# A change to a kernel

A Trainium2 kernel in raw Bass. Each change is traced through the code before it is run; then its result is given, and at the end why.

## The inputs

From the reference program:

~~~python
kernel_name = 'mk_macaron_d1_jaxref_r8_ca2da3'
_drawn_inputs = setup_inputs
def setup_inputs(seed: int=0):
    np.random.seed(seed)
    _w = jnp.asarray
    def _L0_attn_setup():
        import jax, jax.numpy as jnp
        import numpy as np
        HEADS = 16
        def _split_heads(t, h):
            b, y, hd = t.shape
            d = hd // h
            return t.reshape(b, y, h, d).transpose(0, 2, 1, 3).reshape(b * h, y, d)
        def _merge_heads(t, b, h):
            bh, y, d = t.shape
            return t.reshape(b, h, y, d).transpose(0, 2, 1, 3).reshape(b, y, h * d)
        key = jax.random.key(seed)
        ks = jax.random.split(key, 5)
        B, S, D = (8, 512, 128)
        scale = 1.0 / np.sqrt(D)
        x = jax.random.normal(ks[0], (B, S, D), dtype=jnp.float32)
        Wq = jax.random.normal(ks[1], (D, D), dtype=jnp.float32) * scale
        Wk = jax.random.normal(ks[2], (D, D), dtype=jnp.float32) * scale
        Wv = jax.random.normal(ks[3], (D, D), dtype=jnp.float32) * scale
        Wo = jax.random.normal(ks[4], (D, D), dtype=jnp.float32) * scale
        return {'x': x, 'Wq': Wq, 'Wk': Wk, 'Wv': Wv, 'Wo': Wo}
    _L0_attn_in = _L0_attn_setup()
    def _L0_ffn_setup():
        import jax, jax.numpy as jnp
        import numpy as np
        B, S, DIM = (4, 256, 128)
        E, K, HID = (8, 2, 512)
        key = jax.random.key(seed)
        ks = jax.random.split(key, 8)
        init = lambda k, sh: jax.random.normal(k, sh, jnp.float32) * 0.02
        return {'x': jax.random.normal(ks[0], (B, S, DIM), jnp.float32), 'gate_w': init(ks[1], (DIM, E)), 'gate_b': jnp.zeros((E,), jnp.float32), 'w1': init(ks[2], (E, DIM, HID)), 'b1': jnp.zeros((E, HID), jnp.float32), 'w2': init(ks[3], (E, HID, DIM)), 'b2': jnp.zeros((E, DIM), jnp.float32), 'ws1': init(ks[4], (DIM, HID)), 'bs1': jnp.zeros((HID,), jnp.float32), 'ws2': init(ks[5], (HID, DIM)), 'bs2': jnp.zeros((DIM,), jnp.float32)}
    _L0_ffn_in = _L0_ffn_setup()
    _d = {'L0_attn_x': _L0_attn_in['x'], 'L0_attn_Wq': _L0_attn_in['Wq'], 'L0_attn_Wk': _L0_attn_in['Wk'], 'L0_attn_Wv': _L0_attn_in['Wv'], 'L0_attn_Wo': _L0_attn_in['Wo'], 'L0_ffn_gate_w': _L0_ffn_in['gate_w'], 'L0_ffn_gate_b': _L0_ffn_in['gate_b'], 'L0_ffn_w1': _L0_ffn_in['w1'], 'L0_ffn_b1': _L0_ffn_in['b1'], 'L0_ffn_w2': _L0_ffn_in['w2'], 'L0_ffn_b2': _L0_ffn_in['b2'], 'L0_ffn_ws1': _L0_ffn_in['ws1'], 'L0_ffn_bs1': _L0_ffn_in['bs1'], 'L0_ffn_ws2': _L0_ffn_in['ws2'], 'L0_ffn_bs2': _L0_ffn_in['bs2']}
    _x0 = _d['L0_attn_x']
    _d['L0_attn_x'] = jax.random.normal(jax.random.fold_in(jax.random.key(seed), 1), (32, 256, 128), dtype=_x0.dtype)
    del _x0
    return _d
def setup_inputs(seed=0):
    import zlib
    import numpy as np
    out = dict(_drawn_inputs(seed))
    spreads = {'L0_ffn_gate_b': (0.0, 0.1),
     'L0_ffn_b1': (0.0, 0.416),
     'L0_ffn_b2': (0.0, 0.1),
     'L0_ffn_bs1': (0.0, 0.317),
     'L0_ffn_bs2': (0.0, 0.1)}
    factors = {}
    for name, (base, spread) in spreads.items():
        noise = np.random.default_rng([zlib.crc32(name.encode()), seed]).standard_normal(out[name].shape)
        drawn = base * np.exp(spread * noise) if base else spread * noise
        out[name] = jnp.asarray(drawn.astype(out[name].dtype))
    for name, factor in factors.items():
        out[name] = (out[name] * factor).astype(out[name].dtype)
    return out
~~~

## The kernel

This version passes the check below. Parts that the changes do not touch are left out, as marked.

~~~python
from contextlib import ExitStack
import numpy as np
import concourse.bass as bass
from concourse import mybir
F32 = mybir.dt.float32
BF16 = mybir.dt.bfloat16
I32 = mybir.dt.int32
ALU = mybir.AluOpType
ACT = mybir.ActivationFunctionType
AX = mybir.AxisListType
P = 128
HEAD = 8
EPS = 1e-5
BIG = 3.0e38
TILES = 8
HALF = TILES // 2
SEQS = TILES // 2
CHUNK = TILES * P
BT = 4
BLOCK = BT * P
STEPS = 8
RING = 4
AHEAD = 5
# ... lines 24 to 28 left out
def macaron_block(nc, x, wq, wk, wv, wo, gate_w, gate_b, w1, b1, w2, b2, ws1, bs1, ws2, bs2, out):
    batch, seq, dim = x.shape
    experts, _, hidden = w1.shape
    HC = hidden // P
    NX = experts + 1
# ... lines 34 to 37 left out
    per_group = chunks // groups
    gtok = tokens // groups
    SHARED = gtok // BLOCK
    ROUTED = (2 * gtok - experts) // BLOCK + experts
    NB = per_group * STEPS
    LATE = (0, 0, 0, 2)
    ROUTED_AT = [NB - ROUTED - late for late in LATE]
# ... lines 45 to 49 left out
    SROW = DUMMY + BLOCK
    NR = SROW + gtok
    NE = 4 * NB + 8
    K2 = 2 * TILES
    E_BASE = float(np.exp(1.0))
    EXP_BASE = float(np.exp(1.0 / np.sqrt(HEAD)))
    with ExitStack() as ctx:
# ... lines 57 to 113 left out
        first = sb("first", [P, TILES])
        oh = sb("oh", [P, 2, TILES, experts])
        assign = sb("assign", [P, TILES, experts], BF16)
        asum = sb("asum", [P, experts], BF16)
        arow = sb("arow", [P, experts])
# ... lines 119 to 134 left out
        gram = sb("gram", [P, SEQS, P])
# ... lines 136 to 168 left out
        c1 = psum("c1", [P, SEQS, P])
        xload = [sem(f"xload{i}") for i in range(per_group + 1)]
        wload = [sem(f"wload{i}") for i in range(2)]
        w_hi, w_lo = sem("w_hi"), sem("w_lo")
# ... lines 173 to 186 left out
        gate_done, assign_ready, rank_done = sem("gate_done"), sem("assign_ready"), sem("rank_done")
        dlog_ready, edl_ready, idx_ready = sem("dlog_ready"), sem("edl_ready"), sem("idx_ready")
        scattered, shared_stored = [[sem(f"{what}{i}") for i in range(2)] for what in ("scattered", "shared_stored")]
# ... lines 190 to 198 left out
        def norm_count(L, s, which):
            if L < 2:
                return s + L * per_group
# ... lines 202 to 212 stand in the diff
                return dict(tail, combine0=5, combine1=6, combine2=6, stats0=7, norm0=8, gram=8, ga=9, scores=10, turn0a=9,
                            turn0b=10, soft1=10, soft2=12, ct=13, weff=13, out=14, stats1=14, norm1=15, turn1=15, split=15,
# ... lines 215 to 221 stand in the diff
            at = plan(L, s)
            halves = [[] for _ in range(2 * STEPS)]
            for name, part in parts:
                if name in at:
# ... lines 226 to 238 stand in the diff
        def parity(L, s):
            return (s + 1) % 2 if L == 0 else 0
        def wait_apart(eng, sem, value):
# ... lines 242 to 248 stand in the diff
        def first_buffer(L):
            return (L * per_group) - 2
        def buffer_free(eng, sems, per_stage, L, s):
            if L == 0:
                if s >= 2:
                    eng.wait_ge(sems[parity(L, s)], per_stage + (0 if parity(L, s) else 16))
            else:
                eng.wait_ge(sems[0], s * per_stage + (first_buffer(L) * per_stage + 16))
        block = ctx.enter_context(nc.Block())
        @block.sync
        def _(sp):
# ... lines 260 to 262 left out
            sp.sem_inc(shared_stored[0], 16)
            def load_x(c):
                sp.dma_start(X[:, c * TILES:(c + 1) * TILES, :].rearrange("p (b j) d -> p b j d", b=SEQS),
                             x_v[c]).then_inc(xload[min(c, per_group)], 16)
            def load_expert(n):
                e = SH if n == 0 else n - 1
                if n >= 2:
                    sp.wait_ge(w_lo, 2 * (n - 1))
                sp.dma_start(wst[:, n % 2, 0, :], ws1 if e == SH else w1[e]).then_inc(wload[n % 2], 16)
                sp.dma_start(wst[:, n % 2, 1, :].rearrange("p (j d) -> p j d", j=HC),
                             (ws2 if e == SH else w2[e]).rearrange("(j p) d -> p j d", p=P)).then_inc(wload[n % 2], 16)
            def store_shared(L, s):
                wait_apart(sp, split_lo, s + (L * per_group + 1))
                row = s * CHUNK + ((L * NR) + SROW)
                sp.dma_start(xbuf[bass.ds(row, CHUNK), :].rearrange("(p t) d -> p t d", t=TILES),
                             xhl[:, parity(L, s), :, :]).then_inc(shared_stored[parity(L, s)], 16)
# ... lines 279 to 290 left out
            def pad_slots(L):
                sp.wait_ge(table_ready, L + 1)
                for e in range(experts):
                    row = look_up(sp, padrow, e, 4 * NR - BLOCK)
                    sp.dma_start(xbuf[bass.ds(row, BLOCK), :].rearrange("(p j) d -> p j d", j=BT), zero[:, :, :])\
                        .then_inc(padded, 16)
                sp.wait_ge(padded, 16 * experts * (L + 1))
            def fetch_shared(L, s):
                row = s * CHUNK
                if isinstance(s, int) and row >= (SHARED - LATE[L - 2]) * BLOCK:
                    row += (NB - SHARED) * BLOCK
# ... lines 302 to 311 left out
            for c in range(per_group):
                load_x(c)
                if c == 0:
# ... lines 315 to 319 left out
                    sp.dma_start(b1row[experts * HC:NX * HC, :], bs1.rearrange("(j p) -> j p", p=P)).then_inc(aload, 16)
                    sp.dma_start(b2row[0:experts, :], b2).then_inc(aload, 16)
                    sp.dma_start(b2row[experts:NX, :], bs2.rearrange("(a d) -> a d", a=1)).then_inc(aload, 16)
            load_expert(0)
            load_expert(1)
            for c in range(per_group, chunks):
                load_x(c)
            sp.wait_ge(const_ready, 1)
# ... lines 328 to 334 stand in the diff
                        load_expert(n + 2)
                if s == 1:
                    for i in range(2):
                        sp.wait_ge(shared_stored[i], 16 + (0 if i else 16))
                    sp.wait_ge(const_ready, 2)
# ... lines 340 to 354 stand in the diff
                for u in range(STEPS):
                    n = s * STEPS + ((L - 1) * NB + u)
                    if L >= 2 and first and u == 1:
# ... lines 358 to 376 stand in the diff
                sp.wait_ge(y_stored[t], 16 * (NB // RING * 4 + 1))
            for s in range(per_group):
# ... lines 379 to 383 left out
            for t in range(RING):
                sp.wait_ge(block_in[t], 16 * (NB // RING * 4 + 1 + (t < AHEAD - RING)))
        @block.gpsimd
        def _(pool):
# ... lines 388 to 402 left out
            put(pool.memset(asum[:, :], 0.0))
            put(pool.memset(rtab[:, :], DUMMY))
            put(pool.iota(rev[:, :], [[-1, experts]], base=experts, channel_multiplier=0, allow_small_or_imprecise_dtypes=True))
            put(pool.iota(ecap[:, :], [[CAP, experts]], base=0, channel_multiplier=0, allow_small_or_imprecise_dtypes=True))
            put(pool.iota(nidx[:, :], [[1, RT]], base=0, channel_multiplier=0, allow_small_or_imprecise_dtypes=True))
            pool.wait_ge(pool_order, order[0])
            for g in range(4):
                early = SHARED - LATE[g]
                put(pool.iota(rtab[:, g * NB:g * NB + early], [[BLOCK, early]], base=g * NR + SROW, channel_multiplier=0))
                if LATE[g]:
                    put(pool.iota(rtab[:, (g + 1) * NB - LATE[g]:(g + 1) * NB], [[BLOCK, LATE[g]]],
                                  base=g * NR + SROW + early * BLOCK, channel_multiplier=0))
            for m in (idf, idb):
                put(pool.affine_select(out=m[:, :], in_=m[:, :], compare_op=ALU.not_equal, fill=1.0, base=0,
                                       pattern=[[-1, P]], channel_multiplier=1))
            put(pool.affine_select(out=upper[:, :], in_=upper[:, :], compare_op=ALU.is_ge, fill=1.0, base=0,
                                   pattern=[[-1, P]], channel_multiplier=1))
            put(pool.affine_select(out=tri[:, :, :], in_=tri[:, :, :], compare_op=ALU.is_ge, fill=0.0, base=0,
                                   pattern=[[1, experts], [-1, experts]], channel_multiplier=0))
            mk = mask[:, :].rearrange("p (k i) -> p k i", i=HEAD)
            put(pool.affine_select(out=mk, in_=mk, compare_op=ALU.is_ge, fill=0.0, base=0,
                                   pattern=[[-HEAD, P // HEAD], [0, HEAD]], channel_multiplier=1))
            pool.wait_ge(pool_order, order[0])
            pool.affine_select(out=mk, in_=mk, compare_op=ALU.is_ge, fill=0.0, base=HEAD - 1,
                               pattern=[[HEAD, P // HEAD], [0, HEAD]], channel_multiplier=-1).then_inc(const_ready, 1)
            pool.dma_start(xbuf[DUMMY:DUMMY + BLOCK, :].rearrange("(p j) d -> p j d", j=BT), zero[:, :, :]).then_inc(scattered[0], 16)
            pool.sem_inc(combined, FREE)
            def root(n):
                pool.wait_ge(var_ready, n + 1)
                pool.tensor_tensor(rstd[:, :], ve[:, :], mhalf[:, :], ALU.pow).then_inc(rstd_ready, 1)
            def gate_exp(r):
                pool.wait_ge(dlog_ready, r + 1)
                pool.tensor_tensor(edl[:, :], ebase[:, :], dlog[:, :], ALU.pow).then_inc(edl_ready, 1)
# ... lines 436 to 439 left out
            def scatter(r, par, rows=range(K2)):
                if rows[0] == 0:
                    pool.wait_ge(split_lo, r + 1)
                    wait_apart(pool, idx_ready, r + 1)
                for a in rows:
                    pool.indirect_dma_start(xbuf[:, :], bass.IndirectOffsetOnAxis(idx[:, par, a:a + 1], 0),
                                            xhl[:, par, a % TILES, :], None).then_inc(scattered[par], 16)
            def gather(L, s, par=0, rows=range(K2)):
# ... lines 448 to 453 left out
                    wait_apart(pool, gidx_ready, k + 1)
                for a in rows:
# ... lines 456 to 470 stand in the diff
                pool.wait_ge(table_ready, L - 1)
                for t in range(RING):
                    late = 1 if t >= RING - LATE[L - 2] else 0
                    pool.wait_ge(y_stored[t], 16 * (NB // RING * (L - 1) + 1 - late))
# ... lines 475 to 482 stand in the diff
                head_exp((L - 2) * per_group)
                gather(L, 1, 0, part(0, 1))
                root(norm_count(L, 0, 1))
                gather(L, 1, 0, part(1, 8))
# ... lines 487 to 497 stand in the diff
                    if not last:
                        gather(L, s + 1, 0, part(1, 8))
                with pool.Fori(1, per_group - 1) as s:
                    rest(s, False)
                rest(per_group - 1, True)
            scatter(4 * per_group - 1, 0)
            gate_exp(4 * per_group - 1)
            outputs_stored(4)
            with pool.Fori(0, per_group) as s:
# ... lines 507 to 510 left out
            pool.wait_ge(scattered[0], 16 + 16 * K2 * first_buffer(4))
        @block.tensor
        def _(pe):
# ... lines 514 to 517 left out
            pe.transpose(c0[:, 3, 0:NX * HC], b1row[:, :], idf[0:NX * HC, 0:NX * HC])
            pe.transpose(c0[:, 3, NX * HC:NX * HC + NX], b2row[:, :], idf[0:NX, 0:NX]).then_inc(wT_ready, 1)
            pe.wait_ge(wT_sb, 5)
            def turn_half(n, h, bank=None):
# ... lines 522 to 524 left out
                for t in range(HALF):
                    last = pe.transpose((bank or c0)[:, t, :], xn[:, h * HALF + t, :], idf[:, :])
                last.then_inc(xn_turned, 1)
            def turn_both(n):
                turn_half(n, 0)
                turn_half(n, 1, c1)
            def gate(n, r):
                pe.wait_ge(xnT_ready, n * 2 + 2)
                for t in range(TILES):
                    last = pe.matmul(c1[:, 0, t * experts:(t + 1) * experts], xnT[:, t * P:(t + 1) * P], gw[:, :],
                                     start=True, stop=True)
                last.then_inc(gate_done, 1)
            def rank(r):
                pe.wait_ge(assign_ready, r + 1)
# ... lines 539 to 541 left out
                for t in range(1, TILES):
                    last = pe.matmul(o[:, t:, :], onesb[:, :], assign[:, 0:TILES - t, :], start=False, stop=t == TILES - 1)
                last.then_inc(rank_done, 1)
            def count(L):
                pe.wait_ge(sums_ready, L + 1)
                pe.matmul(c1[:, 0, 0:experts], onesb[:, :], asum[:, :], start=True, stop=True).then_inc(count_done, 1)
            def att_gram(n, t):
                pe.wait_ge(xn_ready, n + 1)
                for b in range(SEQS):
                    for j in range(2):
                        v = xn[:, 2 * b + j, :]
                        last = pe.matmul(c1[:, b, :], v, v, start=j == 0, stop=j == 1)
                last.then_inc(gram_done, 1)
            def att_product(ready, t, lhsT, rhs, done):
                pe.wait_ge(ready, t + 1)
                for b in range(SEQS):
                    last = pe.matmul(c1[:, b, :], lhsT[:, b, :], rhs, start=True, stop=True)
                last.then_inc(done, 1)
            def att_out(n, t):
                pe.wait_ge(weff_sb, t + 1)
                pe.wait_ge(xnT_ready, n * 2 + 2)
                for h, bank in enumerate((c0, c1)):
                    for a in range(HALF):
                        tile = h * HALF + a
                        last = pe.matmul(bank[:, a, :], xnT[:, tile * P:(tile + 1) * P], weff[:, tile // 2, :],
                                         start=True, stop=True)
                    last.then_inc(att_done, 1)
            def turn_block(n, slot, landed):
                pe.wait_ge(block_in[slot], landed)
                pe.wait_ge(xT_ready, n + FREE)
                for h in range(2):
                    for j in range(BT):
                        last = pe.transpose(tps[:, h, j, :], xin[:, slot, j, h * P:(h + 1) * P], idb[:, :])
                last.then_inc(turned, 1)
# ... lines 576 to 587 left out
            def turn_y(n, u):
                pe.wait_ge(yT_ready, n + (1 + FREE))
                pe.wait_ge(y_ready, n + FREE)
                for t in range(BT):
                    last = pe.transpose(yps[:, t, :], yT[:, u % 2, t * P:(t + 1) * P], idf[:, :])
                last.then_inc(y_turned, 1)
            def down(n, u, e):
                g = u % 2
                pe.wait_ge(yT_ready, n + FREE)
                for j in range(HC):
# ... lines 598 to 603 left out
                    wl = w2l[:, bass.ds(e, 1), j * P:(j + 1) * P].rearrange("p a d -> p (a d)")
                    pe.matmul(ytps[:, :], wh, gh[:, g, j, :], start=j == 0, stop=False)
                    pe.matmul(ytps[:, :], wh, gl[:, g, j, :], start=False, stop=False)
# ... lines 607 to 636 stand in the diff
                    ("turn0a", lambda: turn_half(n0, 0)),
                    ("ga", lambda: att_product(gram_sb, t_, gram, wkT[:, :], a_done)),
# ... lines 639 to 643 left out
                    ("turn1", lambda: turn_both(n1)),
                    ("gate", lambda: gate(n1, s + L * per_group))])
# ... lines 646 to 653 stand in the diff
                    for piece in pieces[2 * u]:
                        piece()
# ... lines 656 to 659 left out
            for L in range(1, 5):
                iterations(pe, L, blocks_and_chunks)
        @block.scalar
        def _(act):
# ... lines 664 to 666 left out
            act.activation(b1t[:, :], c0[:, 3, 0:NX * HC], ACT.Copy).then_inc(wT_sb, 1)
            act.activation(b2t[:, :], c0[:, 3, NX * HC:NX * HC + NX], ACT.Copy).then_inc(wT_sb, 1)
            def weights_high(n):
                e = SH if n == 0 else n - 1
                act.wait_ge(wload[n % 2], 32 * (n // 2 + 1))
                act.activation(w1h[:, e, :], wst[:, n % 2, 0, :], ACT.Copy).then_inc(w_hi, 1)
                act.activation(w2h[:, e, :], wst[:, n % 2, 1, :], ACT.Copy).then_inc(w_hi, 1)
            def split_high(L, s):
                act.wait_ge(xn_ready, norm_count(L, s, 1) + 1)
                buffer_free(act, scattered, 16 * K2, L, s)
                buffer_free(act, shared_stored, 16, L, s)
                act.activation(xhl[:, parity(L, s), :, 0:P], xn[:, :, :], ACT.Copy).then_inc(split_hi, 1)
            def take_xnT(n, h, bank=None):
                act.wait_ge(xn_turned, n * 2 + (h + 2))
                act.activation(xnT[:, h * HALF * P:(h + 1) * HALF * P], (bank or c0)[:, :, :].rearrange("p t d -> p (t d)"), ACT.Copy)\
                    .then_inc(xnT_ready, 1)
            def take(done, t, dst, kept):
                act.wait_ge(done, t + 1)
                act.activation(dst[:, :, :], c1[:, :, :], ACT.Copy).then_inc(kept, 1)
# ... lines 686 to 705 left out
            def hidden_values(n):
                gelus(n, n, (0, 1), SH)
                high(n, n, 0)
                gelus(n, n, (2, 3), SH)
                high(n, n, 1)
            act.sem_inc(xn_turned, 1)
            act.sem_inc(gelu_done, FREE)
# ... lines 713 to 737 stand in the diff
                    ("turn0b", lambda: take_xnT(n0, 1)),
                    ("ct", lambda: take(ct_done, t_, cT, ct_sb)),
                    ("weff", lambda: take(weff_done, t_, weff, weff_sb)),
                    ("turn1", lambda: (take_xnT(n1, 0), take_xnT(n1, 1, c1))),
                    ("split", lambda: split_high(L, s))])
# ... lines 743 to 749 stand in the diff
                    high(n + 2, u + 2, 0)
                    gelus(n + 2, u + 2, (2, 3), e_next)
                    high(n + 2, u + 2, 1)
                    for piece in pieces[2 * u]:
                        piece()
                    take_y(n, u, s * (16 * STEPS // RING) + 16 * ((L - 1) * NB // RING + u // RING + 1))
                    take_yT(n + 1, u + 1, e_down)
                    for piece in pieces[2 * u + 1]:
                        piece()
            for L in range(1, 5):
                iterations(act, L, blocks_and_chunks)
        @block.vector
        def _(dve):
            class Order:
                base, n = 0, 0
            def step(inst):
                Order.n += 1
                inst.then_inc(dve_order, 1)
            def settle():
                dve.wait_ge(dve_order, Order.base + Order.n)
            def weights_low(n):
                e = SH if n == 0 else n - 1
                dve.wait_ge(w_hi, 2 * n + 2)
                dve.tensor_tensor(w1l[:, e, :], wst[:, n % 2, 0, :], w1h[:, e, :], ALU.subtract).then_inc(w_lo, 1)
                dve.tensor_tensor(w2l[:, e, :], wst[:, n % 2, 1, :], w2h[:, e, :], ALU.subtract).then_inc(w_lo, 1)
            def tile_of(c, t):
                return X[:, bass.ds(c * TILES + t, 1), :].rearrange("p a d -> p (a d)")
            def stats(c, n):
                for t in range(TILES):
                    step(dve.bn_stats(st6[:, t, :], tile_of(c, t)))
                wait_apart(dve, dve_order, Order.base + Order.n)
                for t in range(TILES):
                    step(dve.bn_aggr(mv[:, t, :], st6[:, t, :]))
                settle()
                dve.tensor_scalar(ve[:, :], mv[:, :, 1], EPS, None, ALU.add).then_inc(var_ready, 1)
            def normalise(c, n):
                dve.wait_ge(rstd_ready, n + 1)
                dve.wait_ge(xn_turned, n * 2 + 1)
                for t in range(TILES):
                    last = dve.tensor_scalar(xn[:, t, :], tile_of(c, t),
                                             mv[:, t, 0:1], rstd[:, t:t + 1], ALU.subtract, ALU.mult)
                last.then_inc(xn_ready, 1)
            def split_low(L, s):
                par = parity(L, s)
                dve.wait_ge(split_hi, s + (L * per_group + 1))
                dve.tensor_tensor(xhl[:, par, :, P:2 * P], xn[:, :, :], xhl[:, par, :, 0:P], ALU.subtract).then_inc(split_lo, 1)
# ... lines 796 to 799 left out
            def choose(k, src):
                step(dve.reduce_max(m12[:, k, :], src, AX.X))
                settle()
                step(dve.tensor_tensor(cand[:, :, :], src, over_e(m12[:, k, :]), ALU.is_ge))
                settle()
                step(dve.tensor_tensor(cand[:, :, :], cand[:, :, :], over_t(rev[:, :]), ALU.mult))
                settle()
                step(dve.reduce_max(first[:, :], cand[:, :, :], AX.X))
                settle()
                step(dve.tensor_tensor(oh[:, k, :, :], over_t(rev[:, :]), over_e(first[:, :]), ALU.is_equal))
                settle()
            def route(L, s):
                dve.wait_ge(gate_done, s + (L * per_group + 1))
                step(dve.tensor_tensor(lg[:, :, :], c1[:, 0, 0:TILES * experts].rearrange("p (t e) -> p t e", t=TILES),
                                       over_t(gb[:, :]), ALU.add))
                settle()
                choose(0, lg[:, :, :])
                step(dve.scalar_tensor_tensor(lg2[:, :, :], oh[:, 0, :, :], -BIG, lg[:, :, :], ALU.mult, ALU.add))
                settle()
# ... lines 819 to 836 stand in the diff
                settle()
                dve.tensor_scalar(idx[:, parity(L, s), :], here.rearrange("p a k -> p (a k)"), float(L * NR), None, ALU.add)\
                    .then_inc(idx_ready, 1)
            def weights(L, s):
                c = chunk_of(L, s)
                dve.wait_ge(edl_ready, s + (L * per_group + 1))
                step(dve.tensor_scalar(den[:, :], edl[:, :], 1.0, None, ALU.add))
                settle()
                step(dve.reciprocal(rden[:, :], den[:, :]))
                settle()
# ... lines 847 to 849 left out
            TAIL_STEPS = 12 + 5 + 4
            ROUTE_STEPS = 2 * TILES + TAIL_STEPS
            COMBINE_STEPS = 2 * TILES
            ATT_STEPS = 2 * TILES + 6 + 2
            def table(L):
                def bc(ap, n):
                    return ap.unsqueeze(1).to_broadcast([ap.shape[0], n, experts])
                routed = slice(L * NB + ROUTED_AT[L], L * NB + ROUTED_AT[L] + RT)
                dve.wait_ge(count_done, L + 1)
                step(dve.tensor_copy(cnt[:, :], c1[:, 0, 0:experts]))
                step(dve.memset(asum[:, :], 0.0))
                settle()
                step(dve.tensor_scalar(cnt_i[:, :], cnt[:, :], float(BLOCK - 1), None, ALU.add))
                step(dve.tensor_tensor(padf[:, :], cnt[0:1, :], ecap[0:1, :], ALU.add))
                settle()
                step(dve.tensor_scalar(padrow[:, :], padf[:, :], float(L * NR), None, ALU.add))
                step(dve.tensor_scalar(nb_i[:, :], cnt_i[:, :], BLOCK.bit_length() - 1, None, ALU.arith_shift_right))
                settle()
                step(dve.tensor_copy(nb[:, :], nb_i[:, :]))
                settle()
                step(dve.tensor_tensor(cumm[:, :, :], tri[:, :, :], bc(nb[0:1, :], experts), ALU.mult))
                settle()
                step(dve.reduce_sum(cum[:, :], cumm[:, :, :], AX.X))
                settle()
# ... lines 874 to 900 left out
                dve.tensor_tensor(gix[:, g * per_group:(g + 1) * per_group, :].rearrange("p c k -> p (c k)"), allpos, shift[:, :],
                                  ALU.add).then_inc(table_ready, 1)
            TABLE_STEPS = 24
            def note_sums():
                settle()
                dve.tensor_copy(arow[:, 0:1], asum[:, 0:1]).then_inc(sums_ready, 1)
            def combine_choice(L, s, ch, par=0, times=None):
                k = s + (L - 2) * per_group
                c = chunk_of(L, s)
                if ch == 0:
                    dve.wait_ge(gathered[par], (k + 1 if times is None else times) * (16 * K2))
# ... lines 912 to 917 left out
            def combine_shared(L, s):
# ... lines 919 to 922 left out
                dve.scalar_tensor_tensor(xa, ysh[:, :, :], 0.5, xa, ALU.mult, ALU.add).then_inc(combined, 1)
                wait_apart(dve, combined, k + (1 + FREE))
            def att_soft1(t):
                dve.wait_ge(scores_done, t + 1)
                step(dve.tensor_tensor(gm[:, :, :], c1[:, :, :], mask[:, :].unsqueeze(1).to_broadcast([P, SEQS, P]), ALU.mult))
                settle()
                step(dve.reduce_sum(hd[:, :, :], gm[:, :, :].rearrange("p b (k i) -> p b i k", i=HEAD), AX.X))
                settle()
                step(dve.reduce_max(hmx[:, :], hd[:, :, :], AX.X))
                settle()
                dve.tensor_tensor(hd2[:, :, :], hd[:, :, :], hmx[:, :].unsqueeze(2).to_broadcast([P, SEQS, HEAD]), ALU.subtract)\
                    .then_inc(hd_ready, 1)
            def att_soft2(t):
                dve.wait_ge(exp_ready, t + 1)
                step(dve.reduce_sum(hsum[:, :], hex_[:, :, :], AX.X))
                settle()
                step(dve.reciprocal(hrec[:, :], hsum[:, :]))
                settle()
                step(dve.tensor_tensor(hp[:, :, :], hex_[:, :, :], hrec[:, :].unsqueeze(2).to_broadcast([P, SEQS, HEAD]), ALU.mult))
                settle()
                for b in range(SEQS):
                    last = dve.tensor_tensor(prob[:, b, :].rearrange("p (k i) -> p k i", i=HEAD),
                                             mask[:, :].rearrange("p (k i) -> p k i", i=HEAD),
                                             hp[:, b, :].unsqueeze(1).to_broadcast([P, P // HEAD, HEAD]), ALU.mult)
                last.then_inc(prob_ready, 1)
            def att_add(L, s, t):
                c = chunk_of(L, s)
                for h, bank in enumerate((c0, c1)):
                    dve.wait_ge(att_done, t * 2 + (h + 1))
                    xa = X[:, bass.ds(c * TILES + h * HALF, HALF), :]
                    dve.tensor_tensor(xa, bank[:, :, :], xa, ALU.add).then_inc(att_added, 1)
                wait_apart(dve, att_added, t * 2 + 2)
            ATT_STEPS -= 2
# ... lines 956 to 964 left out
                dve.tensor_tensor(gl[:, g, 2:4, :], g32[:, g, 2:4, :], gh[:, g, 2:4, :], ALU.subtract).then_inc(lo_done, 1)
            dve.sem_inc(xT_ready, FREE)
# ... lines 967 to 978 stand in the diff
                    for n in batch(s):
                        weights_low(n)
# ... lines 981 to 1003 stand in the diff
                n0 = norm_count(L, s, 0)
                n1 = norm_count(L, s, 1)
                t_ = s + (L - 2) * per_group
# ... lines 1007 to 1013 stand in the diff
                    ("combine1", lambda: combine_choice(L, s, 1)),
                    ("combine2", lambda: combine_shared(L, s)),
                    ("stats0", lambda: stats(c, n0)),
                    ("count", note_sums),
                    ("table", lambda: table(L - 1)),
                    ("norm0", lambda: normalise(c, n0)),
                    ("soft1", lambda: att_soft1(t_)),
                    ("soft2", lambda: att_soft2(t_)),
                    ("out", lambda: att_add(L, s, t_)),
                    ("stats1", lambda: stats(c, n1)),
                    ("norm1", lambda: normalise(c, n1)),
                    ("split", lambda: split_low(L, s))])
                for u in range(STEPS):
                    n = s * STEPS + ((L - 1) * NB + u)
                    take_xT(n + 3, u + 3)
                    for piece in pieces[2 * u]:
                        piece()
                    split_block(n + 2, u + 2)
                    for piece in pieces[2 * u + 1]:
# ... lines 1033 to 1054 stand in the diff
                combine_choice(5, s, 1, s % 2)
                combine_shared(5, s)
                total += COMBINE_STEPS
# ... lines 1058 to 1075 left out
~~~

## The check

Each version is built for the chip and then run in the instruction-level simulator with its race detector on. The run must end, and the outputs must be finite and agree with the reference within bounds. A version can fail by a data race, a semaphore race, a deadlock, NaN or inf, wrong values, a read of memory that it has not written, or a refusal by the build. The simulator fills memory that was never written with NaN and refuses most reads of bytes that still belong to an earlier tile.

## Change 1, to the kernel above

~~~diff
--- before.py
+++ after.py
@@ -202,11 +202,13 @@
             return s * 2 + (2 * per_group + (L - 2) * 2 * per_group + which)
         def plan(L, s):
             first = isinstance(s, int)
+            if L == 1 and first:
+                return dict(last_norm=0, last_turn=1, last_split=1, last_gate=2, route=3, rank=4, take_ranks=5, slots=5,
+                            weights=6, count=6, table=7, stats1=9, norm1=11, turn1=13, split=14, gate=15)
             if L == 1:
-                return dict(stats1=0, norm1=2, turn1=4, gate=6, route=7, rank=9, split=10, slots=11, weights=13)
+                return dict(route=0, rank=1, stats1=1, take_ranks=2, slots=2, norm1=3, weights=4, turn1=5, gate=7, split=10)
             if first:
-                tail = dict(route=0, rank=1, slots=2, weights=5) if L > 2 else {}
-                tail.update(count=3, table=4)
+                tail = dict(route=0, rank=1, take_ranks=2, slots=2, weights=5, count=3, table=4)
                 if L == 4:
                     tail.update(weights=10)
                     return dict(tail, combine0=11, combine1=12, combine2=13)
@@ -215,7 +217,7 @@
                             gate=15)
             if L == 4:
                 return dict(combine0=11, combine1=12, combine2=13)
-            return dict(route=0, rank=1, combine0=1, slots=2, combine1=2, combine2=3, stats0=3, weights=4, norm0=4, gram=5,
+            return dict(route=0, rank=1, combine0=1, take_ranks=2, slots=5, combine1=2, combine2=3, stats0=3, weights=6, norm0=4, gram=5,
                         ga=6, scores=7, turn0a=7, turn0b=8, soft1=7, soft2=9, ct=10, weff=11, out=12, stats1=12, norm1=13,
                         turn1=14, split=14, gate=15)
         def place(L, s, parts):
@@ -226,13 +228,10 @@
                     halves[at[name]].append(part)
             return halves
         def tail_of(L, s):
-            if L == 1:
-                return L, s
             return (L - 1, per_group - 1) if isinstance(s, int) else (L, s - 1)
         def iterations(eng, L, body):
-            if L > 1:
-                body(L, 0)
-            with eng.Fori(1 if L > 1 else 0, per_group) as s:
+            body(L, 0)
+            with eng.Fori(1, per_group) as s:
                 body(L, s)
         def chunk_of(L, s):
             return s + (L % groups) * per_group
@@ -242,7 +241,7 @@
             eng.wait_ge(sem, value)
             eng.sem_inc(passed, 1)
         def batch(s):
-            return range(2 * s, 2 * s + 2)
+            return range(2 * s, 2 * s + 2 if s < per_group - 1 else NX)
         def look_up(eng, table, n, most):
             return nc.values_load(table[0:1, bass.ds(n, 1)], engines=[eng.engine], min_val=0, max_val=most,
                                   skip_runtime_bounds_check_because="the table is built from counts that bound its values")
@@ -328,7 +327,7 @@
             for g in range(1, 4):
                 sp.dma_start(xbuf[g * NR + DUMMY:g * NR + DUMMY + BLOCK, :].rearrange("(p j) d -> p j d", j=BT),
                              zero[:, :, :]).then_inc(zero_ready, 16)
-            for s in range(per_group):
+            for s in range(per_group - 1):
                 store_shared(0, s)
                 for n in batch(s):
                     if n + 2 < NX:
@@ -340,15 +339,13 @@
                     for n in range(RING):
                         load_block(n, n)
             sp.wait_ge(zero_ready, 48)
-            for i in range(2):
-                sp.wait_ge(shared_stored[i], 32 + (0 if i else 16))
             sp.wait_ge(scattered[0], 16)
-            sp.wait_ge(scattered[1], 2 * 16 * K2)
+            sp.wait_ge(shared_stored[1], 32)
             for n in range(RING, AHEAD):
                 load_block(n, n % RING)
             def blocks_and_chunks(L, s):
                 first = isinstance(s, int)
-                if L < 4:
+                if L < 4 and not (L == 1 and first):
                     wait_apart(sp, shared_stored[0], s * 16 + (16 * (first_buffer(L) + 1)))
                 if L >= 2 and not first:
                     fetch_shared(L, s)
@@ -358,19 +355,20 @@
                         for t in range(RING):
                             sp.wait_ge(y_stored[t], 16 * (NB // RING * (L - 1) + 1 + (t < u)))
                         fetch_shared(L, s)
+                    if L == 1 and first and n + AHEAD == (SHARED // per_group) * (per_group - 1):
+                        store_shared(0, per_group - 1)
+                        sp.wait_ge(shared_stored[0], 32 + 16)
                     if u + AHEAD == ROUTED_AT[L - 1]:
-                        if L == 1:
-                            wait_apart(sp, scattered[0], s * (16 * K2) + (16 * K2 * first_buffer(L) + 16))
-                        elif first:
+                        if first:
                             pad_slots(L - 1)
                             sp.wait_ge(scattered[0], 16 * K2 * first_buffer(L) + 16)
+                            sp.wait_ge(scattered[1], 2 * 16 * K2)
                     load_block(n + AHEAD, (u + AHEAD) % RING)
                     store_block(L, s, u)
                 if L < 4:
                     store_shared(L, s)
                 else:
                     store_chunk(L, s)
-            pad_slots(0)
             for L in range(1, 5):
                 iterations(sp, L, blocks_and_chunks)
             for t in range(RING):
@@ -456,15 +454,17 @@
                     pool.indirect_dma_start(yg[:, par, a, :], None, ybuf[L % groups][:, :],
                                             bass.IndirectOffsetOnAxis(gidx[:, par, a:a + 1], 0)).then_inc(gathered[par], 16)
             root(norm_count(0, 0, 1))
-            for s in range(per_group):
+            for s in range(per_group - 1):
                 gate_exp(s)
-                if s < per_group - 1:
-                    root(norm_count(0, s + 1, 1))
-                    scatter(s, parity(0, s))
-            with pool.Fori(0, per_group) as s:
+                root(norm_count(0, s + 1, 1))
+                scatter(s, parity(0, s))
+            gate_exp(per_group - 1)
+            scatter(per_group - 1, 0)
+            root(norm_count(1, 0, 1))
+            with pool.Fori(1, per_group) as s:
+                gate_exp(s + (per_group - 1))
                 root(norm_count(1, s, 1))
                 scatter(s + (per_group - 1), 0)
-                gate_exp(s + per_group)
             def part(a, b):
                 return range(a * K2 // 8, b * K2 // 8)
             def outputs_stored(L):
@@ -475,8 +475,7 @@
             for L in range(2, 4):
                 outputs_stored(L)
                 gather(L, 0)
-                if L > 2:
-                    gate_exp(L * per_group - 1)
+                gate_exp(L * per_group - 1)
                 scatter(L * per_group - 1, 0, part(0, 3))
                 root(norm_count(L, 0, 0))
                 scatter(L * per_group - 1, 0, part(3, 8))
@@ -487,11 +486,10 @@
                 def rest(s, last):
                     r = s + (L * per_group - 1)
                     gate_exp(r)
-                    scatter(r, 0, part(0, 2))
                     root(norm_count(L, s, 0))
-                    scatter(r, 0, part(2, 5))
+                    scatter(r, 0, part(0, 4))
                     head_exp(s + (L - 2) * per_group)
-                    scatter(r, 0, part(5, 8))
+                    scatter(r, 0, part(4, 8))
                     if not last:
                         gather(L, s + 1, 0, part(0, 1))
                     root(norm_count(L, s, 1))
@@ -607,30 +605,31 @@
                     last = pe.matmul(ytps[:, :], wl, gh[:, g, j, :], start=False, stop=j == HC - 1)
                 last.then_inc(down_done, 1)
             pe.sem_inc(down_done, FREE)
-            for s in range(per_group):
+            for s in range(per_group - 1):
                 n1 = norm_count(0, s, 1)
                 turn_both(n1)
-                if s == per_group - 1:
+                if s == 2:
                     turn_block(2, 2, 16)
                     up(1, 1, SH)
                 gate(n1, s)
-                if s == per_group - 1:
+                if s == 2:
                     down(0, 0, SH)
                 rank(s)
-                if s == per_group - 2:
+                if s == 1:
                     pe.wait_ge(w_lo, 2)
                     turn_block(0, 0, 16)
                     turn_block(1, 1, 16)
                     up(0, 0, SH)
-            count(0)
-            pe.wait_ge(w_lo, 2 * NX)
             def blocks_and_chunks(L, s):
                 first = isinstance(s, int)
                 n0 = norm_count(L, s, 0)
                 n1 = norm_count(L, s, 1)
                 t_ = s + (L - 2) * per_group
                 Lt, st = tail_of(L, s)
+                n_last = norm_count(0, per_group - 1, 1)
                 pieces = place(L, s, [
+                    ("last_turn", lambda: turn_both(n_last)),
+                    ("last_gate", lambda: gate(n_last, per_group - 1)),
                     ("rank", lambda: rank(st + Lt * per_group)),
                     ("count", lambda: count(L - 1)),
                     ("gram", lambda: att_gram(n0, t_)),
@@ -646,8 +645,10 @@
                 e_next = look_up(pe, etab, s * STEPS + ((L - 1) * NB + 1), SH)
                 for u in range(STEPS):
                     n = s * STEPS + ((L - 1) * NB + u)
-                    if u == ROUTED_AT[L - 1] - 2 and (first or L == 1):
+                    if u == ROUTED_AT[L - 1] - 2 and first:
                         pe.wait_ge(table_ready, L)
+                        if L == 1:
+                            pe.wait_ge(w_lo, 2 * NX)
                     e_down, e_next = e_next, look_up(pe, etab, n + 2, SH)
                     turn_block(n + 3, (u + 3) % RING, s * (16 * STEPS // RING) + 16 * ((L - 1) * NB // RING + (u + 3) // RING + 1))
                     up(n + 2, u + 2, e_next)
@@ -713,25 +714,24 @@
             act.sem_inc(y_ready, FREE)
             act.sem_inc(yT_ready, FREE)
             act.sem_inc(y_turned, FREE)
-            for s in range(per_group):
+            for s in range(per_group - 1):
                 split_high(0, s)
                 take_xnT(norm_count(0, s, 1), 0)
                 take_xnT(norm_count(0, s, 1), 1, c1)
                 for n in batch(s):
                     weights_high(n)
-                if s == per_group - 1:
-                    hidden_values(1)
-                if s == per_group - 2:
-                    hidden_values(0)
-            for n in range(2 * per_group, NX):
-                weights_high(n)
+                if s >= 1:
+                    hidden_values(s - 1)
             take_yT(0, 0, SH)
             def blocks_and_chunks(L, s):
                 first = isinstance(s, int)
                 n0 = norm_count(L, s, 0)
                 n1 = norm_count(L, s, 1)
                 t_ = s + (L - 2) * per_group
+                n_last = norm_count(0, per_group - 1, 1)
                 pieces = place(L, s, [
+                    ("last_turn", lambda: (take_xnT(n_last, 0), take_xnT(n_last, 1, c1))),
+                    ("last_split", lambda: (split_high(0, per_group - 1), [weights_high(n) for n in batch(per_group - 1)])),
                     ("gram", lambda: take(gram_done, t_, gram, gram_sb)),
                     ("turn0a", lambda: take_xnT(n0, 0)),
                     ("ga", lambda: take(a_done, t_, gA, a_sb)),
@@ -743,7 +743,7 @@
                 e_next = look_up(act, etab, s * STEPS + ((L - 1) * NB + 1), SH)
                 for u in range(STEPS):
                     n = s * STEPS + ((L - 1) * NB + u)
-                    if u == ROUTED_AT[L - 1] - 2 and (first or L == 1):
+                    if u == ROUTED_AT[L - 1] - 2 and first:
                         act.wait_ge(table_ready, L)
                     e_down, e_next = e_next, look_up(act, etab, n + 2, SH)
                     gelus(n + 2, u + 2, (0, 1), e_next)
@@ -819,18 +819,19 @@
                 choose(1, lg2[:, :, :])
                 dve.tensor_tensor(assign[:, :, :], oh[:, 0, :, :], oh[:, 1, :, :], ALU.add).then_inc(assign_ready, 1)
                 dve.tensor_tensor(dlog[:, :], m12[:, 1, :], m12[:, 0, :], ALU.subtract).then_inc(dlog_ready, 1)
-            def slots(L, s):
-                r = s + L * per_group
-                dve.wait_ge(rank_done, r + 1)
-                buffer_free(dve, scattered, 16 * K2, L, s)
+            def take_ranks(L, s):
+                dve.wait_ge(rank_done, s + (L * per_group + 1))
                 step(dve.tensor_tensor(rk[:, :, :], c1[:, 0, 0:TILES * experts].rearrange("p (t e) -> p t e", t=TILES),
                                        over_t(ecap[:, :]), ALU.add))
-                dve.wait_ge(assign_ready, r + 1)
+                dve.wait_ge(assign_ready, s + (L * per_group + 1))
                 step(dve.reduce_sum(arow[:, :], assign[:, :, :].rearrange("p t e -> p e t"), AX.X))
+                settle()
+                step(dve.tensor_tensor(asum[:, :], asum[:, :], arow[:, :], ALU.add))
+            def slots(L, s):
+                buffer_free(dve, scattered, 16 * K2, L, s)
                 settle()
                 step(dve.tensor_tensor(pick[:, :, :, :], oh[:, :, :, :],
                                        rk[:, :, :].unsqueeze(1).to_broadcast([P, 2, TILES, experts]), ALU.mult))
-                step(dve.tensor_tensor(asum[:, :], asum[:, :], arow[:, :], ALU.add))
                 settle()
                 here = pos[:, bass.ds(s, 1), :]
                 step(dve.reduce_sum(here.rearrange("p a (k t) -> p (a k) t", k=2), pick[:, :, :, :], AX.X))
@@ -967,12 +968,11 @@
             dve.wait_ge(const_ready, 2)
             dve.wait_ge(xload[0], 16)
             stats(0, norm_count(0, 0, 1))
-            for s in range(per_group):
-                last = s == per_group - 1
+            for s in range(per_group - 1):
                 n1 = norm_count(0, s, 1)
                 normalise(s, n1)
                 split_low(0, s)
-                if last:
+                if s == 2:
                     split_block(0, 0)
                     take_xT(2, 2)
                 if s > 0:
@@ -981,23 +981,19 @@
                 if s == 0:
                     dve.wait_ge(aload, 160)
                 route(0, s)
+                take_ranks(0, s)
                 slots(0, s)
-                if not last:
-                    dve.wait_ge(xload[s + 1], 16)
-                    stats(s + 1, n1 + 1)
+                dve.wait_ge(xload[s + 1], 16)
+                stats(s + 1, n1 + 1)
                 weights(0, s)
                 if s == 0:
                     for n in batch(s):
                         weights_low(n)
-                if s == per_group - 2:
+                if s == 1:
                     take_xT(0, 0)
                     take_xT(1, 1)
-            note_sums()
-            for n in range(2 * per_group, NX):
-                weights_low(n)
             split_block(1, 1)
-            table(0)
-            total = per_group * ROUTE_STEPS + TABLE_STEPS
+            total = (per_group - 1) * ROUTE_STEPS + 2 * TILES
             assert Order.n == total, (Order.n, total)
             dve.wait_ge(xload[per_group], 16 * per_group)
             def blocks_and_chunks(L, s):
@@ -1007,7 +1003,10 @@
                 c = chunk_of(L, s)
                 tail = tail_of(L, s)
                 pieces = place(L, s, [
+                    ("last_norm", lambda: normalise(per_group - 1, norm_count(0, per_group - 1, 1))),
+                    ("last_split", lambda: (split_low(0, per_group - 1), [weights_low(n) for n in batch(per_group - 1)])),
                     ("route", lambda: route(*tail)),
+                    ("take_ranks", lambda: take_ranks(*tail)),
                     ("slots", lambda: slots(*tail)),
                     ("weights", lambda: weights(*tail)),
                     ("combine0", lambda: combine_choice(L, s, 0)),
@@ -1033,22 +1032,21 @@
                         piece()
             CHUNK_STEPS = {1: ROUTE_STEPS, 2: ROUTE_STEPS + COMBINE_STEPS + ATT_STEPS,
                            3: ROUTE_STEPS + COMBINE_STEPS + ATT_STEPS, 4: COMBINE_STEPS}
-            FIRST_STEPS = {2: ROUTE_STEPS - TAIL_STEPS + COMBINE_STEPS + ATT_STEPS + TABLE_STEPS,
+            FIRST_STEPS = {1: ROUTE_STEPS + TABLE_STEPS,
+                           2: ROUTE_STEPS + COMBINE_STEPS + ATT_STEPS + TABLE_STEPS,
                            3: ROUTE_STEPS + COMBINE_STEPS + ATT_STEPS + TABLE_STEPS,
                            4: TAIL_STEPS + COMBINE_STEPS + TABLE_STEPS}
             for L in range(1, 5):
                 per = CHUNK_STEPS[L]
-                if L > 1:
-                    Order.base, Order.n = total, 0
-                    blocks_and_chunks(L, 0)
-                    assert Order.n == FIRST_STEPS[L], (L, Order.n, FIRST_STEPS[L])
-                    total += FIRST_STEPS[L]
-                start = 1 if L > 1 else 0
-                with dve.Fori(start, per_group) as s:
-                    Order.base, Order.n = s * per + (total - start * per), 0
+                Order.base, Order.n = total, 0
+                blocks_and_chunks(L, 0)
+                assert Order.n == FIRST_STEPS[L], (L, Order.n, FIRST_STEPS[L])
+                total += FIRST_STEPS[L]
+                with dve.Fori(1, per_group) as s:
+                    Order.base, Order.n = s * per + (total - per), 0
                     blocks_and_chunks(L, s)
                     assert Order.n == per, (L, Order.n, per)
-                total += (per_group - start) * per
+                total += (per_group - 1) * per
             for s in range(per_group):
                 Order.base, Order.n = total, 0
                 combine_choice(5, s, 0, s % 2, 3 * per_group + s // 2 + 1 if s % 2 == 0 else s // 2 + 1)
~~~

### Trace

**Step 1. The hunks in order.**
- `plan`: L=1 gets a dict for s=0 (`last_norm=0, last_turn=1, last_split=1, last_gate=2, ...`) and a loop dict; a separate `take_ranks` part appears.
- `tail_of`, `iterations`: L=1 now has a peeled first trip and a loop over 1..per_group-1.
- `batch`: the last s covers `2*s` to `NX`.
- sync: the prologue loop is one trip shorter; waits on `shared_stored`, `scattered` and `pad_slots(0)` move into L=1; `store_shared(0, per_group - 1)` moves there too.
- gpsimd: `gate_exp`, `root` and `scatter` are reordered.
- tensor: prologue shortened; `turn_both`, `gate` for chunk 3 become pieces; banks c0, c1; `count(0)` and the `w_lo` wait move.
- scalar: prologue shortened; `last_turn` and `last_split` pieces; `weights_high` of the last batch.
- vector: `slots` split into `take_ranks` (rk, arow, asum, reads c1) and `slots`; prologue shortened; step totals changed.

**Step 2. The constants.** x is (32, 256, 128), so 8192 tokens and, at CHUNK 1024, eight chunks. The lines for `groups` are left out. The two L<2 norm passes and the old leftover loop `range(2 * per_group, NX)` fit groups = 2 and per_group = 4. Then gtok = 4096, SHARED = 8, ROUTED = 8184 // 512 + 8 = 23, NB = 32, ROUTED_AT = [9, 9, 9, 7], NX = 9. `batch(0..3)` becomes {0,1}, {2,3}, {4,5}, {6,7,8}.

**Step 3. PSUM c1 across the prologue edge.** Does `last_turn` overwrite rank sums still being read? `turn_half(n, 1, c1)` for n=3 needs xn of chunk 3, which comes from `normalise(3, 3)`. In the DVE stream that follows `take_ranks(0, 2)`, which steps its read of c1; `slots` then settles. `last.then_inc(xn_ready, 1)` therefore follows the completed read. The exact wait in `turn_half` is left out (lines 522 to 524), but the visible `xn_ready` chain suffices if it is awaited there. Nothing is found in the visible part.

**Step 4. xn and xhl.** `normalise(3, 3)` waits `xn_turned >= 7`; the seed 1 plus two per chunk for chunks 0 to 2 gives 7. The ACT read of xn for chunk 2 ended before `split_low(0, 2)`, which waits `split_hi >= 3`. `split_high(0, 3)` uses parity 0 and waits `scattered[0] >= 256 + 16` and `shared_stored[0] >= 16 + 16`; chunk 1's scatter and store plus the seeds give those values. Closed by `buffer_free`.

**Step 5. sync stores and blocks.** Parities for L=0 are 1, 0, 1, 0. After three prologue stores `shared_stored[1]` reaches 32, matching `sp.wait_ge(shared_stored[1], 32)`, so block 4 (chunk 2) may load. In L=1, s=0, the condition `n + AHEAD == 6` holds at u=1; then `store_shared(0, 3)` waits `split_lo >= 4` and `shared_stored[0]` reaches 48. At u=4 (`u + 5 == 9`) `pad_slots(0)` waits `table_ready >= 1`, and `scattered[0] >= 512 + 16` is met by chunks 1 and 3. The targets are reachable provided that the engines reach half 7, where `table` stands.

**Step 6. Expert weights: who loads which n?** sync issues `load_expert(0)` and `load_expert(1)`, then in the shortened loop:
- s=0, batch {0,1}: loads 2 and 3.
- s=1, batch {2,3}: loads 4 and 5.
- s=2, batch {4,5}: loads 6 and 7.

The old loop's fourth trip, s=3, had n=6 and loaded n=8. The new loop is `for s in range(per_group - 1)`, so batch(3) is never visited by sync. The question is whether another line loads n=8.

The rest of sync's stream holds only `load_block`, `store_block`, `fetch_shared`, `store_shared`, `pad_slots`, `store_chunk` and waits. The moved piece is just `store_shared(0, per_group - 1)` with its wait. The left-out lines are unchanged from a version that already loaded n=8 in the loop. No added line calls `load_expert`.

**Step 7. Who waits for n=8?** On ACT, `last_split` runs `[weights_high(n) for n in batch(per_group - 1)]`, that is n = 6, 7, 8, in half 1 of L=1, s=0.
- n=6: `wload[0] >= 32 * 4 = 128`. Loads 0, 2, 4, 6 give 4 * 32 = 128: passes.
- n=7: `wload[1] >= 128`. Loads 1, 3, 5, 7 give 128: passes.
- n=8: `wload[0] >= 32 * 5 = 160`. The fifth load of that parity is missing, so the value stays at 128.

Each load increments twice by 16, both in `load_expert`. A hidden seed on `wload` is not credible: it would let the passing version read `wst` before its data landed. ACT stands at this wait for ever.

**Step 8. Consequences.** DVE's `last_split` runs `weights_low(8)`, which waits `w_hi >= 18`; ACT has given only 16. DVE never reaches `route`, `count` or `table`. `table_ready` stays at 0, so sync stops in `pad_slots(0)` at u=4 at the latest. PE stops at a wait on ACT's or DVE's output. Pool stops in `gate_exp(3)`, which needs `dlog_ready >= 4` from `route(0, 3)`. No engine can free ACT, because the only producer of `wload` is sync.

**Step 9. Does something hang or race before that?** In the prologue PE runs `up(0, 0, SH)` after `rank(1)`, with `w_lo >= 2` and block 0 loaded by sync at s=1. Before those loads sync's `load_expert(5)` waits `w_lo >= 8`, met by batches 0 and 1 on DVE. `split_block(0, 0)` at s=2 precedes the `down(0, 0, SH)` that consumes it, and ACT's `hidden_values(0)` and `(1)` stand at s=1 and s=2. The order agrees.

For DVE's steps, three routes count 3 * ROUTE_STEPS, and the extra stats of chunk 3 add 2 * TILES = 16, matching the new total. L=1 first: the tail's 21 plus its own stats 16 plus 24 equals `ROUTE_STEPS + TABLE_STEPS`. The build assertions hold.

**Step 10. The other rearrangements.** `take_ranks` adds into asum before `slots`, and `note_sums` settles before signalling, so counts are complete. On Pool, `gate_exp(3)`, `scatter(3, 0)`, `root(4)` follow DVE's signals: dlog, idx (half 5), var (half 9). These would come in that order if DVE moved on.

**Step 11. Weighing.** The missing load of expert n=8 is certain on every schedule, and nothing visible fails sooner. The forecast is a hang: ACT waits for 160 on `wload[0]`, which will stop at 128, and the other engines queue up behind it.

Verdict before the run: it deadlocks (chance of passing: 3 in 100).

### Result

The version deadlocked.

~~~text
DeadlockException: Deadlock detected!
simulate(): machine quiescent with 20 timeline(s) still parked — deadlock:
  core 0 I-11561: parked on SemWait { wait: SyncWait { sync_type: semaphore, id: 105, ant_name: Some("wload0"), wait_mode: sem_ge_imm, wait_value: Some(160), wait_reg: None }, receive_overhead_ns: 8 }
  core 0 I-15862: parked on SemWait { wait: SyncWait { sync_type: semaphore, id: 107, ant_name: Some("w_hi"), wait_mode: sem_ge_imm, wait_value: Some(18), wait_reg: None }, receive_overhead_ns: 7 }
[cut]
~~~

## Trying a fix

Steps 6 and 7 found it: `wload0` parked at 160 is `weights_high(8)`, and `w_hi` parked at 18 is `weights_low(8)`. The shortened sync loop dropped `load_expert(8)`. Issuing it beside the moved `store_shared(0, per_group - 1)` supplies it once `weights_low(6)` can free its buffer.

~~~diff
--- before.py
+++ after.py
@@ -358,4 +358,5 @@
                     if L == 1 and first and n + AHEAD == (SHARED // per_group) * (per_group - 1):
                         store_shared(0, per_group - 1)
+                        load_expert(NX - 1)
                         sp.wait_ge(shared_stored[0], 32 + 16)
                     if u + AHEAD == ROUTED_AT[L - 1]:
~~~

At u=1 sync waits for `w_lo >= 14`, which `weights_low(6)` reaches without expert 8. Two DMAs then bring `wload[0]` to 160, and ACT gives `w_hi` 18. The blocks needed in u=0 were loaded earlier, so the new wait should form no cycle. DVE's step count is unchanged. The main risk is a second fault in the moved pieces, in a left-out wait or in the later layers, that the hang hid. Chance of passing: 80 in 100.

The patched version passed the check.

The run confirms that issuing the load of expert 8 removes the deadlock and that no second fault fails the check; the patched version was not run on a chip. The patch cures the fault and keeps the whole change.

## Why change 1 failed

The rule comes from the code: a wait for a count needs increments that some instruction issues. Before the change sync's fourth prologue trip, with n = 6, called `load_expert(n + 2)`, and that call issued the two loads, and with them the increments, for which the conversion of the last expert waits. A chip would hang too, since the Trainium skill's page on debugging hangs lists unsatisfiable semaphore waits as a cause.

The trace in hindsight. The forecast was right, by the true cause. Step 6 decided it by listing which trips load which expert; steps 7 and 8 turned it into the counts at which two engines park. Those steps hold.

Step 3 rested partly on the omitted wait in `turn_half`, and step 7 argued that no hidden seed on `wload` exists; the parked wait at 160 rules out a seed of 32 or more, which is all that step 7 needed. The first result also settles that the build accepted the step counts of step 9. The trace named no second fault, and the patched version passed, so the check found none behind the hang.

To carry over. When a loop is shortened and its last trip is moved into pieces on several engines, list every call that the dropped trip made, prefetches for later items included, and sum each semaphore's remaining increments against the largest value still waited for.
